# A change to a kernel

A Trainium2 kernel in raw Bass. Each change is traced through the code before it is run; then its result is given, and at the end why.

## The inputs

From the reference program:

~~~python
kernel_name = 'mk_flamingo_gated_d1_seqx_r2_8d81c7'
~~~

The reference program's inputs, by name, type and shape:

~~~text
x: float32 [8, 512, 512]
ctx_1024: float32 [8, 512, 512]
mask_BxS2_ik0: int32 [8, 512]
g_xattn: float32 [1]
g_ffn: float32 [1]
L0_xattn_gamma: float32 [512]
L0_xattn_ctx_gamma: float32 [512]
L0_xattn_Wq: float32 [512, 1024]
L0_xattn_Wkv: float32 [512, 128]
L0_xattn_Wout: float32 [1024, 512]
L0_xattn_Wff1: float32 [512, 4096]
L0_xattn_Wff2: float32 [2048, 512]
L0_ffn_slot_query: float32 [1, 16, 512]
L0_ffn_d_Wq: float32 [512, 512]
L0_ffn_d_Wk: float32 [512, 512]
L0_ffn_d_Wv: float32 [512, 512]
L0_ffn_d_Wo: float32 [512, 512]
L0_ffn_d_bq: float32 [512]
L0_ffn_d_bk: float32 [512]
L0_ffn_d_bv: float32 [512]
L0_ffn_d_bo: float32 [512]
L0_ffn_c_Wq: float32 [512, 512]
L0_ffn_c_Wk: float32 [512, 512]
L0_ffn_c_Wv: float32 [512, 512]
L0_ffn_c_Wo: float32 [512, 512]
L0_ffn_c_bq: float32 [512]
L0_ffn_c_bk: float32 [512]
L0_ffn_c_bv: float32 [512]
L0_ffn_c_bo: float32 [512]
L0_ffn_e_ln_g: float32 [16, 512]
L0_ffn_e_ln_b: float32 [16, 512]
L0_ffn_e_W1: float32 [16, 512, 2048]
L0_ffn_e_b1: float32 [16, 2048]
L0_ffn_e_Wg: float32 [16, 512, 2048]
L0_ffn_e_bg: float32 [16, 2048]
L0_ffn_e_W2: float32 [16, 2048, 512]
L0_ffn_e_b2: float32 [16, 512]
~~~

## The kernel

This version passes the check below. Parts that the changes do not touch are left out, as marked.

~~~python
import concourse.bass as bass
from concourse import mybir
from contextlib import ExitStack
F32 = mybir.dt.float32
F32R = mybir.dt.float32r
I32 = mybir.dt.int32
ALU = mybir.AluOpType
ACT = mybir.ActivationFunctionType
AX = mybir.AxisListType
P = 128
B, S, D = 8, 512, 512
KT = D // P
TT = S // P
H, DH = 16, 64
HP = H // 2
# ... lines 16 to 22 left out
def plain(ap):
    return ap.bitcast(F32)
# ... lines 25 to 39 left out
def rows_mean_var(nc, stats, mean, var, half):
# ... lines 41 to 43 left out
    v.tensor_tensor(mean, col(1), col(4), ALU.add)
    v.tensor_tensor(var, col(2), col(5), ALU.add)
    v.drain()
    v.tensor_scalar(mean, mean, 0.5, None, ALU.mult)
# ... lines 48 to 85 left out
def several_blocks(nc, whole, taken, I, ident, gates, x1_d, x1_out_of_first, x1_stores):
    with ExitStack() as stage:
# ... lines 88 to 98 left out
        ones, bias = mem.sbuf("all_ones", [1, P]), mem.sbuf("all_bias", [1, S])
        mask_i = bias[:, :].bitcast(I32)
# ... lines 101 to 104 left out
        mean, var, spread, rstd = (mem.sbuf(f"all_{n}", [P, 2 * TT]) for n in ("mean", "var", "spread", "rstd"))
# ... lines 106 to 113 left out
        bank = [mem.bank(f"all_bank{i}") for i in range(8)]
# ... lines 115 to 124 left out
        turns = [(i, odd, t) for i in range(HP) for t in range(TT) for odd in range(2)]
# ... lines 126 to 149 left out
        def tensor(pe):
            begin(pe)
            pe.wait_ge(weights_in, 96)
            with pe.Fori(0, B) as b:
                D, A = b * DVE_N, b * ACT_N
# ... lines 155 to 174 left out
                for n, (i, odd, t) in enumerate(turns):
                    if n:
                        after(pe, dve_step, D + (3 + 4 * n))
                    queries = qT[half[odd], i, t * P:(t + 1) * P]
                    nc.tensor.matmul(bank[0][:, :], queries, kk[half[odd], :], start=True, stop=False)
                    nc.tensor.matmul(bank[0][:, :], ones[:, :], bias[:, :], start=False, stop=True).then_inc(pe_step, 1)
# ... lines 181 to 194 left out
        def scalar(act):
            begin(act)
            act.wait_ge(weights_in, 96)
            with act.Fori(0, B) as b:
# ... lines 199 to 210 left out
                for n in range(TURNS):
                    after(act, dve_step, D + (3 + 4 * n + 1))
                    nc.scalar.activation(prob[:, :], bank[0][:, :], ACT.Exp, bias=top[:, 0:1]).then_inc(act_step, 1)
        def vector(dve):
# ... lines 215 to 217 left out
            with dve.Fori(0, B) as b:
                T, A = b * PE_N, b * ACT_N
# ... lines 220 to 222 left out
                nc.vector.tensor_scalar(bias[:, :], mask_i, 0.0, MASKED, ALU.is_equal, ALU.mult)
                nc.vector.drain()
                rows_mean_var(nc, stats[:, :, :], mean[:, :], var[:, :], spread[:, :])
# ... lines 226 to 228 left out
                nc.vector.reciprocal(rstd[:, :], spread[:, :])
                nc.vector.drain()
                for n in range(2 * TT):
                    last = nc.vector.tensor_scalar(rows[:, n, :], rows[:, n, :], mean[:, n:n + 1], rstd[:, n:n + 1], ALU.subtract, ALU.mult)
# ... lines 233 to 235 left out
                for odd in range(2):
                    last = nc.vector.tensor_copy(val[:, :, odd, :], bank[1][:, 0:TT * DH].rearrange("p (j v) -> p j v", j=TT))
                last.then_inc(dve_step, 1)
                with dve.Fori(0, HP * TT) as block:
                    for odd in range(2):
                        after(dve, pe_step, T + block * 6 + (3 + 3 * odd + 1))
# ... lines 242 to 244 left out
                        after(dve, act_step, A + block * 2 + (3 + odd + 1))
# ... lines 246 to 250 left out
                        after(dve, pe_step, T + block * 6 + (3 + 3 * odd + 2))
                        nc.vector.tensor_copy(pT[:, :], bank[1][:, :]).then_inc(dve_step, 1)
                        after(dve, pe_step, T + block * 6 + (3 + 3 * odd + 3))
                        nc.vector.tensor_copy(acc_blocks[half[odd], bass.ds(block, 1), :].rearrange("p o q -> p (o q)"), bank[2][half[odd], 0:P]).then_inc(dve_step, 1)
# ... lines 255 to 259 left out
def cross_attention(nc, whole, taken, I, ident, gates, many, first, x1_d, xnT_d, t_d, PIECES):
    x1_out = whole.enter_context(nc.semaphore("x1_out"))
    several_steps = several_blocks(nc, whole, taken, I, ident, gates, x1_d, x1_out, B * (TT * 16))
    with ExitStack() as stage:
        mem = Memory(nc, stage, whole, taken)
        pair_bank = lambda name: stage.enter_context(nc.psum_tensor(name, [P, 2, 512], F32))
# ... lines 266 to 281 left out
        ROWS = TT + 1
        stats = mem.sbuf("stats", [P, ROWS, 6])
        mv = mem.sbuf("mean_var", [P, ROWS, 2])
        spread, rstd = (mem.sbuf(n, [P, ROWS]) for n in ("spread", "rstd"))
        mean = lambda n: mv[:, n, 0:1]
        mem.sbuf("small_to_next_line", [P, 64 // 4])
        xin = mem.sbuf("xin", [P, TT, D])
# ... lines 289 to 305 left out
        prob_hi = mem.sbuf("prob_hi", [P, 2, S], F32R)
        prob_lo = mem.sbuf("prob_lo", [P, 2, S], F32R)
# ... lines 308 to 313 left out
        SC, MX, OB = (pair_bank(n) for n in ("att_scores", "att_maxima", "att_out"))
        G = [mem.bank(f"att_general{i}") for i in range(2)]
        two = lambda ap: ap.rearrange("p i s -> p (i s)")
        raw_wkv = inv[:, 0, :].rearrange("p (k n) -> p k n", k=KT)
        raw_wq = [two(x_rows[:, 0:2, :]), two(x_rows[:, 2:4, :]), two(wq_place[:, :, :]), two(acc[:, :, :])]
# ... lines 319 to 322 left out
        wo_pairs = lambda t, j: two(t[:, 2 * j:2 * j + 2, :])
# ... lines 324 to 344 left out
        g_ready, g_free = mem.sem("g_ready"), mem.sem("g_free")
        x_hi_done, c_hi_done, q_hi_done, keys_ready = (mem.sem(n) for n in ("x_hi_done", "c_hi_done", "q_hi_done", "keys_ready"))
        max_scores, max_taken, m_turned, m_heads_ready = (mem.sem(n) for n in ("max_scores", "max_taken", "m_turned", "m_heads_ready"))
        scores, hi_probs, probs, low_probs, heads_out, inv_ready, heads_taken, o_done, out_ready, x_added = (
            mem.sem(n) for n in ("scores", "hi_probs", "probs", "low_probs", "heads_out", "inv_ready", "heads_taken", "o_done", "out_ready", "x_added"))
# ... lines 350 to 363 left out
        early = [SC[:, 0, :], SC[:, 1, :], MX[:, 0, :], MX[:, 1, :]]
# ... lines 365 to 367 left out
        bank_of = lambda *what: early[early_bank[what]] if what in early_bank else G[general_bank[what]]
        user_ahead = {what: general[n - 2] for n, what in enumerate(general) if n >= 2} | {what: ("x", 0, early_bank[what]) for what in early_bank if what[0] != "x"}
        late = B - 2
        def out_banks(b):
            return [G[0][:, :], G[1][:, :], MX[:, 0, :], MX[:, 1, :]] if b >= late else [SC[:, 0, :], SC[:, 1, :], MX[:, 0, :], MX[:, 1, :]]
        rows_of = lambda n: slice(0, ROWS) if n > 4 else slice(1, ROWS) if n % 2 else slice(0, 1)
        max_bank = lambda b, i: SC if b == 0 and i % 2 else MX
        max_of = lambda b, i, t: max_bank(b, i)[:, t // 2, t % 2 * 2 * P:(t % 2 + 1) * 2 * P]
        with nc.Block() as block:
            @block.sync
            def _(sp):
# ... lines 379 to 390 left out
                def following(b):
                    if b + 1 < B:
                        sp.wait_ge(g_ready, turned("x", b, KT - 1))
                        sp.dma_start(xin[:, :, :], x_v[b + 1]).then_inc(x_in, 16)
                    if b + 1 < B:
                        sp.wait_ge(g_ready, turned("c", b, 0))
# ... lines 397 to 402 left out
                for t in range(TT):
                    sp.dma_start(xin[:, t, :], x_v[0][:, t, :]).then_inc(first_in[t // 2], 16)
# ... lines 405 to 422 left out
                for b in range(B):
# ... lines 424 to 438 left out
                    if b == late:
                        sp.wait_ge(many_ready, 1)
                        sp_many = sp.value_load(many[0:1, 0:1], min_val=0, max_val=1)
                        sp.wait_ge(g_ready, len(order))
# ... lines 443 to 454 left out
            def _(pe):
                def claim(*what):
                    if what in user_ahead:
                        pe.wait_ge(g_free, turned(*user_ahead[what]))
                    return bank_of(*what)
                def turn_first():
                    for t in range(TT):
                        pe.wait_ge(x_normed, t + 1)
                        for k in range(KT):
                            last = nc.tensor.transpose(bank_of("x", 0, k)[:, t * P:(t + 1) * P], xin[:, t, k * P:(k + 1) * P], ident[:, :])
                            if t == TT - 1:
                                last.then_inc(g_ready, 1)
                def turn_x(b, k):
                    if k == 0:
                        pe.wait_ge(x_normed, TT + b)
                    bank = claim("x", b, k)
                    for t in range(TT):
                        last = nc.tensor.transpose(bank[:, t * P:(t + 1) * P], xin[:, t, k * P:(k + 1) * P], ident[:, :])
                    last.then_inc(g_ready, 1)
                def turn_context(b):
                    pe.wait_ge(c_normed, b + 1)
                    bank = claim("c", b, 0)
                    for k in range(KT):
                        last = nc.tensor.transpose(bank[:, k * P:(k + 1) * P], craw[:, k * P:(k + 1) * P], ident[:, :])
                    last.then_inc(g_ready, 1)
                def keys_values(b):
                    bank = claim("kv", b, 0)
# ... lines 482 to 494 left out
                    last.then_inc(g_ready, 1)
                def queries(b, i):
                    bank = claim("q", b, i)
# ... lines 498 to 501 left out
                    last.then_inc(g_ready, 1)
# ... lines 503 to 507 left out
                def first_queries():
                    for ks in (range(KT - 1), [KT - 1]):
                        for i in range(2):
                            for k in ks:
# ... lines 512 to 517 left out
                                last = query_part(0, i, k, bank_of("q", 0, i))
                            if k == KT - 1:
                                last.then_inc(g_ready, 1)
# ... lines 521 to 525 left out
                        pe.wait_ge(max_taken, i - 1)
                    if i == 0:
                        pe.wait_ge(keys_ready, b + 1)
                        if b >= 2:
                            pe.wait_ge(x_added, (b - 1) * TT)
                    for t in range(TT):
                        rows = slice(t * P, (t + 1) * P)
                        last = nc.tensor.matmul(max_of(b, i, t), q_hi[:, i, rows], k_max[:, :, :].rearrange("p o k -> p (o k)"), start=True, stop=True)
                    last.then_inc(max_scores, 1)
                def turn_maxima(b):
                    pe.wait_ge(max_taken, (b + 1) * HP)
                    if b:
                        pe.wait_ge(heads_taken, b * HP)
                    for t in range(TT):
                        last = nc.tensor.transpose(OB[0:MC, 0, t * P:(t + 1) * P], m_rows[:, t, :], ident[:, :])
                    last.then_inc(m_turned, 1)
                def pair_scores(b, i):
                    pe.wait_ge(g_free, turned("q", b, i))
                    if i == 0:
                        pe.wait_ge(m_heads_ready, b + 1)
# ... lines 546 to 552 stand in the diff
                    for half, odd in zip(halves, range(2)):
                        at = odd * DH + i
                        last = nc.tensor.matmul(SC[:, odd, :], minus[half, at:at + 1].to_broadcast([DH, P]), m_heads[half, :], start=False, stop=True)
                    last.then_inc(scores, 1)
                def pair_out(b, i):
                    hi, lo = v_hi[b % 2], v_lo[b % 2]
                    cols = [slice(DH, 3 * DH), slice(0, P)]
                    pe.wait_ge(hi_probs, b * HP + i + 1)
                    if b or i:
                        pe.wait_ge(heads_taken, b * HP + i)
# ... lines 563 to 570 stand in the diff
                    pe.wait_ge(o_done, b * HP + i + 1)
                    banks = out_banks(b)
                    for t in tiles:
                        if i == 0 and b > late:
                            pe.wait_ge(x_added, late * TT + t + 1)
# ... lines 576 to 582 stand in the diff
                            last = nc.tensor.matmul(banks[t], o[:, i, t * P:(t + 1) * P], w[:, i, :],
                                                    start=i == 0 and n == 0, stop=i == HP - 1 and n == 2)
                        if i == HP - 1:
                            last.then_inc(out_ready, 1)
                def last_outputs(b):
                    pe.wait_ge(o_done, (b + 1) * HP)
                    for t in range(TT):
                        output(b, HP - 2, [t])
                        output(b, HP - 1, [t])
                pe.wait_ge(ident_ready, 1)
                pe.wait_ge(flags_ready, 1)
                nc.tensor.transpose(OB[:, 0, 0:B * TT], bias_rows, ident[0:B * TT, 0:B * TT])
                nc.tensor.matmul(OB[0:1, 1, 0:B * TT], live_col, ident[0:B * TT, 0:B * TT], start=True, stop=True)
                pe.wait_ge(gam_in, 32)
                nc.tensor.transpose(gam_turned, gam_rows, ident[0:2 * KT, 0:2 * KT]).then_inc(flags_turned, 1)
                turn_first()
                pe.wait_ge(flags_ready, 2)
                nc.tensor.matmul(OB[:, 1, 0:B * TT], ones, flat(is_first), start=True, stop=True).then_inc(flags_turned, 1)
                first_queries()
                queries(0, 2)
# ... lines 603 to 663 left out
            def _(act):
                def high_x(b, k):
                    if k == 0 and b:
                        act.wait_ge(xnT_out, b * 32)
                    act.wait_ge(g_ready, turned("x", b, k))
                    nc.scalar.activation(nT_hi[:, k, :], bank_of("x", b, k)[:, :], ACT.Copy, scale=gam[:, 0, k:k + 1]).then_inc(x_hi_done, 1)
                def high_context(b):
                    act.wait_ge(g_ready, turned("c", b, 0))
                    nc.scalar.copy(two(cT_hi[:, :, :]), bank_of("c", b, 0)[:, :]).then_inc(c_hi_done, 1)
                def high_queries(b, i):
                    act.wait_ge(g_ready, turned("q", b, i))
                    nc.scalar.activation(q_hi[:, i, :], bank_of("q", b, i)[:, :], ACT.Copy, scale=q_scale).then_inc(q_hi_done, 1)
                def deviations(n):
                    act.wait_ge(var_ready, n)
                    rows = rows_of(n)
                    nc.scalar.activation(spread[:, rows], spread[:, rows], ACT.Ln)
                    act.drain()
                    nc.scalar.activation(rstd[:, rows], spread[:, rows], ACT.Exp, scale=-0.5).then_inc(rstd_ready, 1)
                def exponentials(b, i):
                    bias = first_bias[:, b:b + 1]
                    act.wait_ge(scores, b * HP + i + 1)
# ... lines 685 to 691 stand in the diff
                        act.wait_ge(heads_taken, b * HP + i - 1)
                    for odd in range(2):
                        nc.scalar.activation(inv[halves[odd], i % 2, :], OB[halves[1 - odd], odd, :], ACT.Ln)
                def inverses(b, i):
                    act.drain()
                    nc.scalar.activation(inv[:, i % 2, :], inv[:, i % 2, :], ACT.Exp, scale=-1.0).then_inc(inv_ready, 1)
                act.dma_start(gam_rows[0:KT, :], I["L0_xattn_gamma"].rearrange("(k p) -> k p", p=P)).then_inc(gam_in, 16)
                act.dma_start(gam_rows[KT:2 * KT, :], I["L0_xattn_ctx_gamma"].rearrange("(k p) -> k p", p=P)).then_inc(gam_in, 16)
                act.dma_start(gates[:, 0:1], I["g_xattn"].unsqueeze(0).to_broadcast([P, 1])).then_inc(gates_in, 16)
                act.dma_start(gates[:, 1:2], I["g_ffn"].unsqueeze(0).to_broadcast([P, 1])).then_inc(gates_in, 16)
                act.wait_ge(gates_in, 32)
                nc.scalar.activation(gates[:, :], gates[:, :], ACT.Tanh)
                act.dma_start(raw_wkv, I["L0_xattn_Wkv"].rearrange("(k p) n -> p k n", p=P)).then_inc(wkv_in, 16)
                nc.scalar.preload_act_table_set("natural_log_exp_and_others")
                def high_wq(k):
                    act.wait_ge(wq_in[k], 16)
                    nc.scalar.copy(wq_hi[:, k, :], raw_wq[k]).then_inc(w_hi_done, 1)
                deviations(1)
                for k in range(KT):
# ... lines 711 to 757 left out
            def _(pool):
# ... lines 759 to 772 left out
                def norm(n):
                    src = craw[:, :] if n == 0 else xin[:, n - 1, :]
                    last = nc.gpsimd.tensor_scalar(src, src, mean(n), rstd[:, n:n + 1], ALU.subtract, ALU.mult)
# ... lines 776 to 815 left out
            def _(dve):
                def row_stats(b, rows):
                    for n in rows:
# ... lines 819 to 824 left out
                        nc.vector.bn_stats(stats[:, n, :], craw[:, :] if n == 0 else xin[:, n - 1, :])
# ... lines 826 to 847 left out
                def low_x(b, k):
                    dve.wait_ge(x_hi_done, b * KT + k + 1)
                    nc.vector.scalar_tensor_tensor(nT_lo[:, k, :], bank_of("x", b, k)[:, :], gam[:, 0, k:k + 1], plain(nT_hi[:, k, :]),
                                                   ALU.mult, ALU.subtract).then_inc(g_free, 1)
                def low_context(b):
                    dve.wait_ge(c_hi_done, b + 1)
                    nc.vector.tensor_tensor(two(cT_lo[:, :, :]), bank_of("c", b, 0)[:, :], two(plain(cT_hi[:, :, :])), ALU.subtract).then_inc(g_free, 1)
                def keys_values(b):
                    dve.wait_ge(g_ready, turned("kv", b, 0))
                    bank, par = bank_of("kv", b, 0), b % 2
# ... lines 858 to 863 left out
                    nc.vector.tensor_tensor(v_lo[par][:, mid], bank[:, P:P + DH], plain(v_hi[par][:, mid]), ALU.subtract).then_inc(g_free, 1)
                    nc.vector.drain()
                    nc.vector.tensor_reduce(k_sum[:, :], plain(k_max[:, 0, :]), AX.X, ALU.add)
                    nc.vector.drain()
                    nc.vector.tensor_tensor(k_sum[:, :], k_sum[:, :], inv_count[:, :], ALU.mult)
                    nc.vector.drain()
                    for half, odd in zip(halves, range(2)):
                        nc.vector.scalar_tensor_tensor(k_max[half, odd, :], dead[half, :], k_sum[half, 0:1], plain(k_max[half, 0, :]), ALU.mult, ALU.add)
                    nc.vector.drain()
                    nc.vector.memset(plain(k_max[halves[1], 0, :]), 0.0).then_inc(keys_ready, 1)
                    nc.vector.drain()
                def low_queries(b, i):
                    dve.wait_ge(q_hi_done, b * HP + i + 1)
                    nc.vector.scalar_tensor_tensor(q_lo[:, i, :], bank_of("q", b, i)[:, :], q_scale, plain(q_hi[:, i, :]),
                                                   ALU.mult, ALU.subtract).then_inc(g_free, 1)
                def maxima(b, i):
                    dve.wait_ge(max_scores, b * HP + i + 1)
                    tops = m_rows[:, :, i:i + DH + 1:DH]
                    nc.vector.tensor_reduce(tops, max_bank(b, i)[:, :, :].rearrange("p h (u o k) -> p (h u) o k", u=2, o=2), AX.X, ALU.max).then_inc(max_taken, 1)
                def maxima_by_head(b):
# ... lines 884 to 891 stand in the diff
                        dve.wait_ge(o_done, b * HP + i - 1)
                    for half, odd in zip(halves, range(2)):
                        last = nc.vector.tensor_tensor(acc[half, i % 2, :], OB[half, odd, :], inv[half, i % 2, :], ALU.mult)
                    last.then_inc(heads_taken, 1)
                def add_rows(b, tiles):
                    dve.wait_ge(xres_in, (b + 1) * (TT * 16))
                    for t in tiles:
                        dve.wait_ge(out_ready, b * TT + t + 1)
                        nc.vector.scalar_tensor_tensor(x_rows[:, t, :], out_banks(b)[t], gates[:, 0:1], x_rows[:, t, :],
                                                       ALU.mult, ALU.add).then_inc(x_added, 1)
                nc.vector.memset(ones, 1.0)
                def split_wq(k):
                    dve.wait_ge(w_hi_done, k + 1)
                    nc.vector.tensor_tensor(wq_lo[:, k, :], raw_wq[k], plain(wq_hi[:, k, :]), ALU.subtract).then_inc(wq_lo_dve, 1)
                dve.wait_ge(masks_in, 16)
                nc.vector.tensor_scalar(bias_rows, mask_rows, 0.0, MASKED, ALU.is_equal, ALU.mult)
                for j in range(TT):
                    nc.vector.memset(from_end[:, :, j:j + 1], float(TT - j))
                nc.vector.drain()
# ... lines 911 to 934 left out
                for t in range(TT):
                    nc.vector.tensor_scalar(xin[:, t, :], xin[:, t, :], mean(1 + t), rstd[:, 1 + t:2 + t], ALU.subtract, ALU.mult).then_inc(x_normed, 1)
# ... lines 937 to 952 left out
                nc.vector.tensor_scalar(craw[:, :], craw[:, :], mean(0), rstd[:, 0:1], ALU.subtract, ALU.mult).then_inc(c_normed, 1)
# ... lines 954 to 1035 left out
        self.nc, self.I, self.xnT_d = nc, I, xnT_d
# ... lines 1037 to 1059 left out
def feed_forward(nc, whole, taken, I, gates, early, turned_place, x_stats, load_slot, x1_begun, x1_d, xnT_d, t_d, made_pieces):
    with ExitStack() as stage:
# ... lines 1062 to 1087 left out
        DN = [mem.bank(f"ff_down{i}") for i in range(2)]
# ... lines 1089 to 1247 left out
        def tensor(pe, slot):
# ... lines 1249 to 1257 left out
            def plain_group(n):
                X, Y, Z = UP[3 * n:3 * n + 3]
                W = w1_of(n)
                A = [[W[:, :, 0, :], W[:, :, 1, :]], [a21[:, n, :, :], W[:, :, 6, :]]]
                pe.wait_ge(first_lo, 3 * (n + 1))
                for j, (b, arrival) in enumerate(((early.b11, factor_in[A11_B11]), (early.b21, factor_in[A12_B21]))):
                    pe.wait_ge(arrival, 16)
                    one = multiply(Y, A[0][j], b, j == 0, j == 1)
                    two = multiply(X, A[1][j], b, j == 0, j == 1)
                one.then_inc(product[A12_B21], 1)
                two.then_inc(product[A22_T4], 1)
                for j, (b, arrival) in enumerate(((early.b12, early.b12_in), (factor[S4_B22], factor_in[S4_B22]))):
                    pe.wait_ge(arrival, 16)
                    one = multiply(Z, A[0][j], b, j == 0, j == 1)
                    two = multiply(DN[n % 2], A[1][j], b, j == 0, j == 1)
                one.then_inc(product[S4_B22], 1)
                two.then_inc(product[S3_T3], 1)
# ... lines 1275 to 1609 left out
def slot_places(nc, stack, low_bytes):
# ... lines 1611 to 1613 left out
    xin = sbuf("y_xin", [P, TT, D])
# ... lines 1615 to 1617 left out
    return w, xin, vectors
# ... lines 1619 to 1628 left out
def slot_attention(nc, whole, I, ident, x_stats, slot_w, weights_in, wo_in, xin, x_in, vectors, small_in, ff, x1_stored, ff_down, low_bytes, o2T, hT, x1_d, yT_d):
    with ExitStack() as stage:
# ... lines 1631 to 1647 left out
        mean, var, rstd, half = (mem.sbuf(f"y_{n}", [P, B * TT]) for n in ("mean", "var", "rstd", "half"))
# ... lines 1649 to 1658 left out
        A = [mem.sbuf(f"A_{part}", [P, KT, HS], F32R) for part in ("hi", "lo")]
# ... lines 1660 to 1684 left out
        G = [mem.bank(f"slot_general{i}") for i in range(6)]
        SC = [mem.bank(f"slot_scores{i}") for i in range(2)]
        w1_in, wg_in, w2_in = ([mem.sem(f"e_{n}_in{i}") for i in range(2)] for n in ("w1", "wg", "w2"))
        gains_in, bias_in = mem.sem("d_gains_in"), mem.sem("e_bias_in")
        y_ready, yn_hi_done, yn_lo_done, *yT_out = (mem.sem(f"d_{n}") for n in ("y_ready", "yn_hi", "yn_lo", "yT_hi_out", "yT_lo_out"))
        g_ready, g_hi, g_free = (mem.sem(f"d_{n}") for n in ("g_ready", "g_hi", "g_free"))
# ... lines 1691 to 1695 left out
        KEPT = {what: n + 1 for n, what in enumerate(
            ["first_variances", "sqT", "qT", "q_diag", *(f"A_lo{g}" for g in range(CH)), "shift", "other_variances", "oT", "o1", "last_variance", "h_in"])}
        order = [("y", 0, k) for k in range(KT)]
        for b in range(B):
            order += [("z", b - 1, 0)] if b >= 1 else []
            order += [("y", b + 1, k) for k in range(KT)] if b + 1 < B else []
            order += [("z", b - 1, 1)] if b >= 1 else []
            order += [("p", b, i) for i in range(2)]
        order += [("z", B - 1, i) for i in range(2)]
        use = {what: n for n, what in enumerate(order)}
        bank_at = lambda n: n % len(G)
        bank_of = lambda *what: G[bank_at(use[what])]
        done = lambda *what: use[what] + 1
        splits = [what for what in order if what[0] in "yp"]
        split_done = {what: n + 1 for n, what in enumerate(splits)}
        heads = lambda t, g: t.rearrange("p k (c g s) -> p g k c s", c=KT, g=CH)[:, g]
        small = lambda bank: bank[:, 0:KT * KT * NS].rearrange("p (k c s) -> p k c s", k=KT, c=KT)
        flat = lambda t, i: t[:, 2 * i:2 * i + 2, :].rearrange("p t n -> p (t n)")
        EARLY = 2 * TT
# ... lines 1715 to 1721 stand in the diff
                sp.wait_ge(g_hi, split_done["y", b, KT - 1])
                sp.dma_start(yT_d[0][b], plain(yT[0][:, :, :])).then_inc(yT_out[0], 16)
                sp.wait_ge(g_free, done("y", b, KT - 1))
                sp.dma_start(yT_d[1][b], plain(yT[1][:, :, :])).then_inc(yT_out[1], 16)
            x_out, all_stores = x1_stored
            keep(0)
            sp.dma_start(bv_col[:, :], I["L0_ffn_d_bv"].rearrange("(k p) -> p k", p=P), allow_slow_non_contiguous=True).then_inc(gains_in, 16)
            for i in range(2):
# ... lines 1730 to 1739 stand in the diff
                if b < 4:
                    load_w2_part(sp, second_w2, I["L0_ffn_e_W2"][1], b, w2_in[1])
                if b == 4:
                    load_w2_part(sp, first_w2, I["L0_ffn_e_W2"][0], 2, w2_in[0])
                if b == 1:
                    sp.wait_ge(built, BUILT[f"A{CH - 1}"])
                    load_w1_part(sp, first_w1, I["L0_ffn_e_W1"][0], 1, w1_in[0])
                    sp.dma_start(b2[:, :], I["L0_ffn_e_b2"]).then_inc(gains_in, 16)
                    sp.dma_start(bo_rows[:, :], I["L0_ffn_d_bo"].unsqueeze(0).to_broadcast([P, D])).then_inc(gains_in, 16)
                if b == 2:
                    for to, name in ((o1, "slot_query"), (e_gain, "e_ln_g"), (e_shift, "e_ln_b")):
                        rows = I[f"L0_ffn_{name}"]
                        rows = rows if name == "slot_query" else rows.unsqueeze(0)
                        sp.dma_start(to[:, :], rows.to_broadcast([B, NS, D])).then_inc(gains_in, 16)
            sp.wait_ge(scored, B * 2)
            load_w1_part(sp, first_w1, I["L0_ffn_e_W1"][0], 0, w1_in[0])
            for part in range(2):
                sp.wait_ge(yT_out[part], B * 16)
                load_w2_part(sp, first_w2, I["L0_ffn_e_W2"][0], part, w2_in[0])
            sp.wait_ge(yn_lo_done, B)
            load_w1_part(sp, first_w1, I["L0_ffn_e_W1"][0], 2, w1_in[0])
            sp.wait_ge(g_ready, done("z", B - 2, 1))
            for k in (0, 2):
                load_w1_part(sp, first_wg, I["L0_ffn_e_Wg"][0], k, wg_in[0])
            sp.wait_ge(g_ready, done("z", B - 1, 1))
            for n, rows in enumerate(bias_rows):
                sp.dma_start(rows, I["L0_ffn_e_" + ("b1", "bg")[n]]).then_inc(bias_in, 16)
            for k in (1, 3):
                load_w1_part(sp, first_wg, I["L0_ffn_e_Wg"][0], k, wg_in[0])
            sp.wait_ge(g_ready, len(order))
            load_w2_part(sp, first_w2, I["L0_ffn_e_W2"][0], 3, w2_in[0])
            sp.wait_ge(built, BUILT["slots_out"])
            load_w1(sp, second_wg, I["L0_ffn_e_Wg"][1], wg_in[1])
            load_w1_part(sp, second_w1, I["L0_ffn_e_W1"][1], 0, w1_in[1])
        def claim(pe, *what):
            n = use[what]
            if n >= len(G):
                pe.wait_ge(g_free, n - len(G) + 1)
            elif bank_at(n) < CH:
                pe.wait_ge(kept, KEPT[f"A_lo{bank_at(n)}"])
            else:
# ... lines 1781 to 1792 stand in the diff
                last = nc.tensor.transpose(G[4][:, k * NS:(k + 1) * NS], sq[:, k * P:(k + 1) * P], ident[0:NS, 0:NS])
            last.then_inc(built, 1)
            pe.wait_ge(weights_in, 32)
            for c in range(KT):
                for k in range(KT):
                    last = nc.tensor.transpose(G[c][:, k * P:(k + 1) * P], wk[:, k, c * P:(c + 1) * P], ident[:, :])
                last.then_inc(built, 1)
        def make_queries(pe):
            pe.wait_ge(kept, KEPT["sqT"])
            for c in range(KT):
                for k in range(KT):
                    last = nc.tensor.matmul(G[5][:, c * NS:(c + 1) * NS], wq[:, k, c * P:(c + 1) * P], sqT[:, k, :], start=k == 0, stop=k == KT - 1)
            last.then_inc(built, 1)
        def make_products(pe):
            pe.wait_ge(copied, COPIED[f"wkT{KT - 1}"])
            pe.wait_ge(kept, KEPT["qT"])
            for c in range(KT):
                for k in range(KT):
                    for g in range(CH):
# ... lines 1812 to 1823 left out
        def tensor(pe):
            def score(b):
# ... lines 1826 to 1830 left out
                for i in range(2):
                    n = 0
                    for k in range(KT):
                        for a, m in products([t[:, k, i * P:(i + 1) * P] for t in A], [t[:, k, :] for t in yT]):
                            last = nc.tensor.matmul(SC[i][:, :], a, m, start=n == 0, stop=n == 3 * KT - 1)
                            n += 1
                    last.then_inc(scored, 1)
            def turn_probs(b):
                pe.wait_ge(scaled, b + 1)
                for j in range(2):
                    bank = claim(pe, "p", b, j)
# ... lines 1842 to 1845 left out
                    last.then_inc(g_ready, 1)
            def sums(b, j):
                pe.wait_ge(g_free, done("p", b, 1))
                pe.wait_ge(yn_lo_done, b + 1)
                bank = claim(pe, "z", b, j)
# ... lines 1851 to 1857 left out
                last.then_inc(g_ready, 1)
# ... lines 1859 to 1884 left out
            for k in range(KT):
                nc.tensor.matmul(G[1][:, k * P:(k + 1) * P], o1[:, k * P:(k + 1) * P], ident[:, :], start=True, stop=False)
                last = nc.tensor.matmul(G[1][:, k * P:(k + 1) * P], b2[:, k * P:(k + 1) * P], every[:, :], start=False, stop=True)
            last.then_inc(built, 1)
            pe.wait_ge(kept, KEPT["h_in"])
            for k in range(KT):
                last = nc.tensor.transpose(G[3][:, k * P:(k + 1) * P], h_in[:, :].rearrange("r (p k) -> r k p", k=KT)[:, k, :], ident[:, :])
            last.then_inc(built, 1)
        def first_copies(act):
            nc.scalar.preload_act_table_set("natural_log_exp_and_others")
            act.wait_ge(kept, KEPT["first_variances"])
            nc.scalar.activation(rstd[:, 0:EARLY], var[:, 0:EARLY], ACT.Ln)
            act.drain()
            nc.scalar.activation(rstd[:, 0:EARLY], rstd[:, 0:EARLY], ACT.Exp, scale=-0.5).then_inc(copied, 1)
            for c in range(KT):
                act.wait_ge(built, BUILT[f"w_turned{c}"])
                nc.scalar.copy(wkT[:, c, :], G[c][:, :]).then_inc(copied, 1)
            for g in range(CH):
                act.wait_ge(built, BUILT[f"A{g}"])
                nc.scalar.copy(heads(A[0], g), small(G[g])).then_inc(copied, 1)
# ... lines 1905 to 1911 stand in the diff
        def row_copies(act, b):
            if b:
                act.wait_ge(yT_out[0], b * 16)
                act.wait_ge(scored, b * 2)
            for k in range(KT):
                act.wait_ge(g_ready, done("y", b, k))
                nc.scalar.copy(yT[0][:, k, :], bank_of("y", b, k)[:, :]).then_inc(g_hi, 1)
        def scalar(act):
            def probs(b):
                for i in range(2):
                    act.wait_ge(g_ready, done("p", b, i))
                    nc.scalar.copy(flat(pT[0], i), bank_of("p", b, i)[:, :]).then_inc(g_hi, 1)
            def exp(b):
                act.wait_ge(nb_ready, b + 1)
                for i in range(2):
                    nc.scalar.activation(prob[:, i, :], SC[i][:, :], ACT.Exp, bias=nb[:, i:i + 1], accum_out=total[:, i:i + 1]).then_inc(exps, 1)
            act.wait_ge(kept, KEPT["other_variances"])
            nc.scalar.activation(rstd[:, EARLY:], var[:, EARLY:], ACT.Ln)
            act.drain()
            nc.scalar.activation(rstd[:, EARLY:], rstd[:, EARLY:], ACT.Exp, scale=-0.5).then_inc(copied, 1)
            for b in range(B):
# ... lines 1933 to 1936 left out
                probs(b)
# ... lines 1938 to 1940 left out
            nc.scalar.activation(last_rstd, last_rstd, ACT.Exp, scale=-0.5).then_inc(copied, 1)
# ... lines 1942 to 1946 left out
                nc.gpsimd.tensor_tensor(yn[1][:, b % 2], y[:, :, :], plain(yn[0][:, b % 2]), ALU.subtract).then_inc(yn_lo_done, 1)
            pool.wait_ge(gains_in, 6 * 16)
            nc.gpsimd.tensor_tensor(o1[:, :], o1[:, :], bo_rows[:, :], ALU.add).then_inc(yn_lo_done, 1)
        def statistics(first, last):
            part = slice(first, last)
            rows_mean_var(nc, x_stats[:, part, :], mean[:, part], var[:, part], half[:, part])
            nc.vector.tensor_scalar(var[:, part], var[:, part], EPS, None, ALU.add).then_inc(kept, 1)
        def refine(r, variance, scratch):
            nc.vector.tensor_tensor(scratch, variance, r, ALU.mult)
            nc.vector.drain()
            nc.vector.tensor_tensor(scratch, scratch, r, ALU.mult)
            nc.vector.drain()
            nc.vector.tensor_scalar(scratch, scratch, -0.5, 1.5, ALU.mult, ALU.add)
            nc.vector.drain()
            nc.vector.tensor_tensor(r, r, scratch, ALU.mult)
            nc.vector.drain()
        def norm(dve, b):
            dve.wait_ge(x_in, b * 16 + 16)
            if b:
# ... lines 1966 to 1973 stand in the diff
            for k in range(KT):
                dve.wait_ge(g_hi, split_done["y", b, k])
                nc.vector.tensor_tensor(yT[1][:, k, :], bank_of("y", b, k)[:, :], plain(yT[0][:, k, :]), ALU.subtract).then_inc(g_free, 1)
        def first_statistics(dve):
            nc.vector.tensor_reduce(own_rows[:, :], ident[:, :].rearrange("p (g r) -> p g r", g=CH), AX.X, ALU.add)
            nc.vector.tensor_copy(every[:, :].rearrange("p (b s) -> p b s", b=B), ident[0:NS, 0:NS].unsqueeze(1).to_broadcast([NS, B, NS]))
            statistics(0, EARLY)
            dve.wait_ge(built, BUILT["slot_queries_turned"])
            nc.vector.tensor_copy(sqT[:, :, :].rearrange("p k s -> p (k s)"), G[4][:, 0:KT * NS]).then_inc(kept, 1)
        def keep_queries(dve):
            dve.wait_ge(built, BUILT["q"])
            for c in range(KT):
                last = nc.vector.tensor_scalar(qT[:, c, :], G[5][:, c * NS:(c + 1) * NS], bq_col[:, c:c + 1], SD ** -0.5, ALU.add, ALU.mult)
            last.then_inc(kept, 1)
            nc.vector.drain()
            nc.vector.tensor_tensor(q_diag[:, :, :, :], qT[:, :, :].unsqueeze(2).to_broadcast([P, KT, CH, NS]),
                                    own_rows[:, :].unsqueeze(1).unsqueeze(3).to_broadcast([P, KT, CH, NS]), ALU.mult).then_inc(kept, 1)
            dve.wait_ge(copied, COPIED["first_rstd"])
            refine(rstd[:, 0:EARLY], var[:, 0:EARLY], half[:, 0:EARLY])
# ... lines 1993 to 2001 left out
        def vector(dve):
            def prob_lows(b):
                for i in range(2):
                    dve.wait_ge(g_hi, split_done["p", b, i])
                    nc.vector.tensor_tensor(flat(pT[1], i), bank_of("p", b, i)[:, :], plain(flat(pT[0], i)), ALU.subtract).then_inc(g_free, 1)
            def maxima(b):
                for i in range(2):
                    dve.wait_ge(scored, b * 2 + i + 1)
                    nc.vector.tensor_reduce(top[:, i:i + 1], SC[i][:, :], AX.X, ALU.max)
# ... lines 2011 to 2021 left out
            def sums(b, j):
                dve.wait_ge(g_ready, done("z", b, j))
                nc.vector.tensor_copy(zT[:, 2 * j:2 * j + 2, :, b, :], bank_of("z", b, j)[:, :].rearrange("p (k h s) -> p k h s", k=2, h=SH)).then_inc(g_free, 1)
            statistics(EARLY, B * TT)
            norm(dve, 1)
            for b in range(B):
                maxima(b)
                if b == 0:
                    dve.wait_ge(copied, COPIED["other_rstd"])
                    refine(rstd[:, EARLY:], var[:, EARLY:], half[:, EARLY:])
# ... lines 2032 to 2102 left out
def experts(nc, whole, I, ident, hT, o2T, early_w, w1_in, wg_in, w2_in, bias_rows, bias_in):
    with ExitStack() as stage:
# ... lines 2105 to 2119 left out
        with nc.sbuf_tensor("c_wqT", [P, KT, D], F32) as wqT:
            pass
        mem.sbuf("w1_1_place", [P, KT, FF])
        with nc.sbuf_tensor("c_lent", [P, 4, KT, D], F32) as lent:
# ... lines 2124 to 2137 left out
        h_ready, u_ready, g_ready, u_taken, g_taken, turned, pre_ready, silu_ready, ug_ready = (
            mem.sem(f"e_{n}") for n in ("h_ready", "u_ready", "g_ready", "u_taken", "g_taken", "turned", "pre_ready",
# ... lines 2140 to 2159 left out
        with nc.Block() as block:
            @block.sync
            def _(sp):
# ... lines 2163 to 2166 left out
                with sp.Fori(1, E // 2) as turn:
                    for i in range(2):
# ... lines 2169 to 2171 left out
                        sp.wait_ge(g_ready, turn * 2 + (i - 1))
                        load_w1(sp, wg[i], of(I["L0_ffn_e_Wg"], e), wg_in[i])
                sp.wait_ge(g_ready, E - 1)
# ... lines 2175 to 2191 left out
            def _(pe):
                def grow(e, i, between=None):
                    pe.wait_ge(h_ready, e + 1)
                    for bank, w, arrival, value, taken, ready in ((UP[0], w1[i], w1_in[i], in_parts(e, i), u_taken, u_ready),
                                                                  (UP[1], wg[i], wg_in[i], arrived(e, i) + 48 * (1 - i), g_taken, g_ready)):
# ... lines 2197 to 2292 left out
            def _(dve):
# ... lines 2294 to 2296 left out
                def start(e, i):
                    dve.wait_ge(g_ready, e + 1)
# ... lines 2299 to 2342 left out
def token_attention(nc, whole, I, ident, gates, low_bytes, early_weights, o2T, bo_place, x1_d, yT_d, out):
    lent, wo, wqT, bias, wk_in, wv_in, wo_in, c_small_in = early_weights
    wk, wv = (lent[:, i, :, :] for i in (1, 2))
    with ExitStack() as stage:
# ... lines 2347 to 2351 left out
        PB = TT // 2
# ... lines 2353 to 2381 left out
        SC = [mem.bank(f"c_scores{i}") for i in range(PB)]
        TB = [mem.bank(f"c_turned{i}") for i in range(PB)]
        OB = [mem.bank(f"c_out{i}") for i in range(TT)]
# ... lines 2385 to 2390 left out
        spare, every_bank = [*TB, *OB], [*TB, *OB, *SC]
# ... lines 2392 to 2415 left out
        turned_bank = lambda b, j: (SC if b == B - 1 else TB)[j]
        def arrived(b, size):
            return (b // 2 + 1) * size
        with nc.Block() as block:
# ... lines 2420 to 2454 left out
            def _(pe):
                def claim(*what):
                    u = unit[what]
                    users = [n for n in range(u) if bank_at[n] == bank_at[u]]
                    if users:
                        pe.wait_ge(*freed(units[users[-1]]))
                    return of_bank(*what)
                def keys(k):
                    banks = [claim("wk", k, g) for g in range(CH)]
# ... lines 2464 to 2469 left out
                def values(b):
                    banks = [claim("vw", b, t) for t in range(HT)]
# ... lines 2472 to 2480 left out
                def scores(b):
                    pe.wait_ge(yT_in[b % 2], arrived(b, 32))
                    for j in range(PB):
                        if b:
                            pe.wait_ge(sc_taken, (b - 1) * PB + j + 1)
                        for t in range(2):
                            n = 0
                            tok = (2 * j + t) * P
                            for k in range(KT):
                                for a, w in products([y[:, k, tok:tok + P] for y in yT[b % 2]], [w[:, k, b, :] for w in WK]):
                                    last = nc.tensor.matmul(SC[j][:, t * HS:(t + 1) * HS], a, w, start=n == 0, stop=n == 3 * KT - 1)
# ... lines 2492 to 2525 left out
                bank = claim("k")
# ... lines 2527 to 2532 left out
                banks = [claim("bk", g) for g in range(CH)]
                for c in range(KT):
                    for g in range(CH):
                        rows = slice(g * SD, (g + 1) * SD)
                        last = nc.tensor.matmul(banks[g][:, c * P:(c + 1) * P], bias["q"][rows, c:c + 1].to_broadcast([SD, P]), kT[rows, c, :], start=True, stop=True)
# ... lines 2538 to 2542 left out
                bank = claim("v")
# ... lines 2544 to 2568 left out
            def _(act):
                def exp(b):
                    for j in range(PB):
                        act.wait_ge(shifted, b * PB + j + 1)
                        nc.scalar.activation(prob[b % 2][:, j, :, :], prob[b % 2][:, j, :, :], ACT.Exp).then_inc(exps, 1)
# ... lines 2574 to 2612 left out
            def _(pool):
                pool.wait_ge(w_free, dve_done["v",])
                for odd in range(2):
                    last = nc.gpsimd.tensor_tensor(v_pairs[:, :, :, odd, :].rearrange("p k b s -> p (k b) s"), v_biased[:, :, :].rearrange("p k (b s) -> p (k b) s", b=B),
                                                   odd_rows[:, odd:odd + 1].unsqueeze(2).to_broadcast([P, KT * B, NS]), ALU.mult)
# ... lines 2618 to 2625 left out
            def _(dve):
                by_head = lambda j, i: prob[i][:, j, :, :].rearrange("p t (h s) -> p (t h) s", s=NS)
                per_slot = lambda a: a.unsqueeze(2).to_broadcast([P, 2 * SH, NS])
                def shift(b):
                    if b >= 2:
                        dve.wait_ge(turned, (b - 1) * PB)
                    for j in range(PB):
                        dve.wait_ge(scored, b * PB + j + 1)
                        nc.vector.tensor_tensor(prob[b % 2][:, j, :, :], SC[j][:, :].rearrange("p (t n) -> p t n", t=2),
# ... lines 2635 to 2674 left out
                for c in range(KT):
                    last = nc.vector.tensor_scalar(kT[:, c, :], of_bank("k")[:, c * P:(c + 1) * P], bias["k"][:, c:c + 1], SD ** -0.5, ALU.add, ALU.mult)
# ... lines 2677 to 2684 left out
                nc.vector.tensor_tensor(v_biased[:, :, :], of_bank("v")[:, :].rearrange("p (k n) -> p k n", k=KT),
                                        bias["v"][:, :].unsqueeze(2).to_broadcast([P, KT, P]), ALU.add).then_inc(w_free, 1)
# ... lines 2687 to 2765 left out
    arrays, I = {}, {}
# ... lines 2767 to 2769 left out
        I[name] = nc.dram_tensor(f"in_{name}", a.shape, mybir.dt.from_np(a.dtype), kind="ExternalInput").ap()
# ... lines 2771 to 2773 left out
~~~

## The check

Each version is built for the chip and then run in the instruction-level simulator with its race detector on. The run must end, and the outputs must be finite and agree with the reference within bounds. A version can fail by a data race, a semaphore race, a deadlock, NaN or inf, wrong values, a read of memory that it has not written, or a refusal by the build. The simulator fills memory that was never written with NaN and refuses most reads of bytes that still belong to an earlier tile.

## Change 1, to the kernel above

~~~diff
--- before.py
+++ after.py
@@ -546,7 +546,7 @@
                         if 1 <= b <= late:
                             pe.wait_ge(x_added, (b - 1) * TT + 2)
                     if b or i:
-                        pe.wait_ge(low_probs, b * HP + i)
+                        pe.wait_ge(low_probs, 2 * (b * HP + i))
                     for n, (kk, q) in enumerate(products((k_hi[b % 2], k_lo[b % 2]), (q_hi, q_lo))):
                         for half, odd in zip(halves, range(2)):
                             nc.tensor.matmul(SC[:, odd, :], kk[half, :], q[half, i, :], start=n == 0, stop=False)
@@ -563,8 +563,8 @@
                     for odd in range(2):
                         nc.tensor.matmul(OB[:, odd, :], hi[:, cols[odd]], prob_hi[:, odd, :], start=True, stop=False)
                         nc.tensor.matmul(OB[:, odd, :], lo[:, cols[odd]], prob_hi[:, odd, :], start=False, stop=False)
-                    pe.wait_ge(low_probs, b * HP + i + 1)
                     for odd in range(2):
+                        pe.wait_ge(low_probs, 2 * (b * HP + i) + odd + 1)
                         last = nc.tensor.matmul(OB[:, odd, :], hi[:, cols[odd]], prob_lo[:, odd, :], start=False, stop=True)
                     last.then_inc(heads_out, 1)
                 def output(b, i, tiles=range(TT)):
@@ -576,7 +576,7 @@
                         if i == 0 and t == 0 and b == late:
                             pe.wait_ge(g_free, len(order))
                         if i == 0 and t == 0 and b < late:
-                            pe.wait_ge(low_probs, (b + 1) * HP)
+                            pe.wait_ge(low_probs, 2 * (b + 1) * HP)
                         if i == 0 and t == 2 and b <= late:
                             pe.wait_ge(max_taken, (b + 2) * HP)
                         for n, (o, w) in enumerate(products((oT_hi, oT_lo), (wo_hi, wo_lo))):
@@ -685,7 +685,9 @@
                     if b or i:
                         act.wait_ge(heads_out, b * HP + i)
                     nc.scalar.activation(two(prob_hi[:, :, :]), two(SC[:, :, :]), ACT.Exp, bias=bias).then_inc(hi_probs, 1)
-                    nc.scalar.activation(two(SC[:, :, :]), two(SC[:, :, :]), ACT.Exp, bias=bias).then_inc(probs, 1)
+                    act.drain()
+                    for odd in range(2):
+                        nc.scalar.activation(SC[:, odd, :], SC[:, odd, :], ACT.Exp, bias=bias).then_inc(probs, 1)
                 def logarithms(b, i):
                     act.wait_ge(heads_out, b * HP + i + 1)
                     if b * HP + i >= 2:
@@ -884,8 +886,9 @@
                     dve.wait_ge(m_turned, b + 1)
                     nc.vector.tensor_copy(m_heads[0:MC, :], OB[0:MC, 0, :]).then_inc(m_heads_ready, 1)
                 def low_probs_of(b, i):
-                    dve.wait_ge(probs, b * HP + i + 1)
-                    nc.vector.tensor_tensor(two(prob_lo[:, :, :]), two(SC[:, :, :]), two(plain(prob_hi[:, :, :])), ALU.subtract).then_inc(low_probs, 1)
+                    for odd in range(2):
+                        dve.wait_ge(probs, 2 * (b * HP + i) + odd + 1)
+                        nc.vector.tensor_tensor(prob_lo[:, odd, :], SC[:, odd, :], plain(prob_hi[:, odd, :]), ALU.subtract).then_inc(low_probs, 1)
                 def normalise(b, i):
                     dve.wait_ge(inv_ready, b * HP + i + 1)
                     if b * HP + i >= 2:
@@ -1715,7 +1718,7 @@
         def load_rows(sp, b):
             sp.dma_start(xin[:, :, :], x_v[b]).then_inc(x_in, 16)
         def second_rows(sp):
-            sp.wait_ge(y_ready, 1)
+            sp.wait_ge(y_ready, TT)
             load_rows(sp, 1)
         def sync(sp):
             def keep(b):
@@ -1730,10 +1733,10 @@
                 sp.wait_ge(x_out[i], all_stores)
             for b in range(B):
                 if b + 2 < B:
-                    sp.wait_ge(y_ready, b + 2)
+                    sp.wait_ge(y_ready, (b + 2) * TT)
                     load_rows(sp, b + 2)
                 if b == B - 2:
-                    sp.wait_ge(y_ready, B)
+                    sp.wait_ge(y_ready, B * TT)
                     load_w1_part(sp, first_w1, I["L0_ffn_e_W1"][0], 3, w1_in[0])
                 if b + 1 < B:
                     keep(b + 1)
@@ -1781,12 +1784,13 @@
                 pe.wait_ge(kept, KEPT["shift"])
             return bank_of(*what)
         def turn_rows(pe, b):
-            pe.wait_ge(y_ready, b + 1)
-            for k in range(KT):
-                bank = claim(pe, "y", b, k)
-                for t in range(TT):
+            for t in range(TT):
+                pe.wait_ge(y_ready, b * TT + t + 1)
+                for k in range(KT):
+                    bank = bank_of("y", b, k) if t else claim(pe, "y", b, k)
                     last = nc.tensor.transpose(bank[:, t * P:(t + 1) * P], y[:, t, k * P:(k + 1) * P], ident[:, :])
-                last.then_inc(g_ready, 1)
+                    if t == TT - 1:
+                        last.then_inc(g_ready, 1)
         def turn_weights(pe):
             pe.wait_ge(small_in, 48)
             for k in range(KT):
@@ -1905,7 +1909,7 @@
             values(act, 0)
             row_copies(act, 0)
         def values(act, b):
-            act.wait_ge(y_ready, b + 1)
+            act.wait_ge(y_ready, (b + 1) * TT)
             if b >= 2:
                 act.wait_ge(g_ready, done("z", b - 2, 1))
             nc.scalar.copy(yn[0][:, b % 2], y[:, :, :]).then_inc(yn_hi_done, 1)
@@ -1966,8 +1970,7 @@
                 dve.wait_ge(yn_lo_done, b)
             for t in range(TT):
                 n = b * TT + t
-                last = nc.vector.tensor_scalar(y[:, t, :], xin[:, t, :], mean[:, n:n + 1], rstd[:, n:n + 1], ALU.subtract, ALU.mult)
-            last.then_inc(y_ready, 1)
+                nc.vector.tensor_scalar(y[:, t, :], xin[:, t, :], mean[:, n:n + 1], rstd[:, n:n + 1], ALU.subtract, ALU.mult).then_inc(y_ready, 1)
         def row_lows(dve, b):
             if b:
                 dve.wait_ge(yT_out[1], b * 16)
~~~

### Trace

1. Hunks in order.
   - `pair_scores`: the `low_probs` wait becomes `2 * (b * HP + i)`.
   - `pair_out`: the one `low_probs` wait moves inside the `odd` loop. It touches OB banks and `prob_lo`.
   - `output`: the wait becomes `2 * (b + 1) * HP`, ahead of output into SC.
   - `exponentials`: adds `act.drain()` and splits the in-place Exp on SC into two banks, with two `probs` increments.
   - `low_probs_of`: two subtractions, two `low_probs` increments.
   - `second_rows`, `load_rows` and the W1 part load: `y_ready` thresholds times TT = 4.
   - `turn_rows`: the `t` loop goes outside the `k` loop, claims happen only at t = 0, and G banks are filled across k.
   - `values`: threshold `(b + 1) * TT`.
   - `norm`: `y_ready` is incremented once per row tile.

2. Counts of `probs` and `low_probs`, with HP = 8 and n = b*8 + i.
   - Turn n = 0: ACT raises `probs` to 1, then 2. DVE waits for 1 and 2, and raises `low_probs` to 1 and 2. PE waits for 1 before odd 0 and 2 before odd 1.
   - Turn n = 27: DVE waits for 55 and 56, and PE's `2*27 + odd + 1` gives 55 and 56.
   - Turn n = 63 ends at 128.
   - `pair_scores` at n waits for 2n, which is both halves of turn n-1.
   - `output` for b = 3 waits for `2 * 4 * 8` = 64, which is both halves of n = 31.
   - Every printed threshold agrees, and each semaphore has one incrementing engine.

3. Does DVE reading SC while ACT still writes SC collide in PSUM? `pair_bank` gives `[P, 2, 512]` F32, so each `odd` slice is 2048 bytes. Each is the target of single 512-column matmuls, so each slice is one bank. ACT's second Exp writes `SC[:, 1, :]` while DVE reads `SC[:, 0, :]`. The Trainium skill's PSUM page forbids two engines on the same bank and quadrant, and states that different banks run clean. DVE touches bank 1 only after `probs` reaches 2n+2, carried by the very Exp that writes it.

4. Could the in-place Exp overwrite scores that the first Exp still reads? The first activation reads both SC banks into `prob_hi`. The new `act.drain()` stands before the first in-place write, and a drain waits for the engine to go idle. The same drain means `prob_hi` is complete before any `probs` increment, so DVE's `plain(prob_hi[:, odd, :])` is written data.

5. Could `prob_lo[:, 0, :]` be overwritten while PE reads turn n-1? ACT waits `heads_out, b * HP + i` before the `prob_hi` activation of turn n. That increment sits on the last matmul of `pair_out` n-1, and matmuls complete in program order. DVE's write follows `probs` 2n+1, which comes after that wait. The order is transitive and closed. The same wait protects `prob_hi`.

6. Accumulation in `pair_out`. Groups are open at the same time in `OB[:, 0, :]` and `OB[:, 1, :]`, which are separate banks. Each starts with `start=True`, and the final matmul for each still carries `stop=True`. The wait between the two final matmuls does not alter flags. `heads_out` is on the odd 1 matmul, the last in program order.

7. Does a wait cycle appear here? PE for turn n, odd 1, needs the second DVE subtraction. That needs ACT's second Exp, whose own waits in `exponentials` are `scores` of turn n and `heads_out` of turn n-1. Nothing between the two ACT halves or the two DVE halves waits on PE. No cycle.

8. Operand legality. The ACT Exp goes fp32 PSUM to fp32 PSUM, and the DVE subtraction takes one PSUM input and one SBUF input. Both are allowed, and 4-byte alignment holds.

9. `y_ready` counts. `norm(0)` gives 1 to 4, `norm(1)` 5 to 8, and `norm(7)` ends at 32.
   - `second_rows` waits for 4, after all of `xin` for b = 0 has been read.
   - The load for b + 2 waits for `(b + 2) * 4`: at b = 0 that is 8, the end of `norm(1)`; at b = 5 it is 28, the end of `norm(6)`.
   - `B * TT` = 32 is the final one.
   - `values` at b waits for 4(b+1), and it reads all of `y`.
   - `turn_rows` at b = 3, t = 2 waits for 15, which is exactly tile 2 of b = 3.

10. `turn_rows` now holds four claimed banks before finishing any. Can that deadlock? `claim` waits `g_free, n - 6 + 1`, for user n-6. For the four y's starting at n0, the highest user required is n0+3-6 = n0-3, which precedes the group.
    - b = 1: n = 4 to 7. n = 6 and 7 need `g_free` 1 and 2, from `row_lows` of b = 0.
    - b = 2: order gives p0 at 8 and 9, z at 10, y at 11 to 14. n = 14 needs `g_free` 9, which is user 8, the first p of b = 0.
    - b = 3: y at 19 to 22 needs up to user 16, the first p of b = 1.

    No group needs its own member freed. `g_free` is counted in `order`, so the DVE frees these users before reaching this group's lows. The full middle of the DVE loop is left out, but the needed users come earlier in that order.

11. Can four banks alias? Consecutive n modulo 6 gives distinct banks, for example 11 to 14 in banks 5, 0, 1, 2. `bank_of` at t > 0 returns the same bank as the claim.

12. First trip, b = 0: users 0 to 3 wait on `kept` through `claim` at t = 0, before any transpose into that bank. Later tiles use the same banks, so the missing claim at t = 1 to 3 drops nothing.

13. Are results complete when `g_ready` rises? The increments are on t = 3, k = 0..3, in that order. In-order PE completion puts t = 0..2 of each bank before them. ACT's `done("y", b, k)` counts remain n+1. The tiles occupy disjoint 128-column ranges and nothing accumulates, so clearing written bits costs no data.

14. Could `norm(b)` overwrite `y` while PE still transposes b-1? The visible wait in `norm` is `yn_lo_done, b`, covering the value readers. For PE, `row_lows(b-1)` waits on `g_hi` of k = 3, which needs `g_ready` after the last transpose. For b = 1 the call order is `first_statistics`, then the left-out part, then `norm(dve, 1)`. The exact placement for later b is left out. The new `g_ready` for k = 3 still means all sixteen transposes, so that chain is not weakened.

15. Race between DVE writing `y[:, t+1, :]` and PE reading `y[:, t, :]`: disjoint bytes, each tile covered by its own increment.

16. Left-out lines could hold other waits on `low_probs`, `probs` or `y_ready`. None is printed with an old count, and no verdict can rest on them.

17. Weighing: no printed line gives a fault. The riskiest new access is DVE reading `SC[:, 0, :]` beside ACT writing `SC[:, 1, :]`, closed by the bank split and `dve.wait_ge(probs, 2 * (b * HP + i) + odd + 1)`. Next is the four-bank claim, closed by `g_free, n - len(G) + 1` reaching only user n0-3. The forecast is a pass.

Verdict before the run: it passes the check (chance of passing: 88 in 100).

### Result

The version passed the check.

## Why change 1 passed

A near version failed with a data race:

~~~text
RaceCondition: Single-core race (core 0)
WRITE(y_xin) without proper synchronization with prior op READ(y_xin) which is DVE instruction #1706, but this WRITE is only synchronized with DVE instructions through #1704. The current op is SDMA packets on HWDGE queue of SP (qSPDynamicHW) engines 0,1,2,3,4,5,6,7,8,9,10,11,12,13,14,15 (#535 on engine 0).
[cut]
~~~

From that version to this one:

~~~diff
--- before.py
+++ after.py
@@ -1719,5 +1719,5 @@
             sp.dma_start(xin[:, :, :], x_v[b]).then_inc(x_in, 16)
         def second_rows(sp):
-            sp.wait_ge(y_ready, 1)
+            sp.wait_ge(y_ready, TT)
             load_rows(sp, 1)
         def sync(sp):
@@ -1734,8 +1734,8 @@
             for b in range(B):
                 if b + 2 < B:
-                    sp.wait_ge(y_ready, b + 2)
+                    sp.wait_ge(y_ready, (b + 2) * TT)
                     load_rows(sp, b + 2)
                 if b == B - 2:
-                    sp.wait_ge(y_ready, B)
+                    sp.wait_ge(y_ready, B * TT)
                     load_w1_part(sp, first_w1, I["L0_ffn_e_W1"][0], 3, w1_in[0])
                 if b + 1 < B:
~~~

`norm` now increments `y_ready` after each of its four row tiles, so every consumer of a whole batch must count in fours. The easiest break is the reload of `xin`, a single buffer: `load_rows` overwrites all of it while DVE may still be reading later tiles.

The lines that keep it right are `sp.wait_ge(y_ready, TT)` in `second_rows` and `sp.wait_ge(y_ready, (b + 2) * TT)` in `sync`. Batch 1 is loaded at 4. At b = 0 the next load waits for 8, and at b = 5 for 28, the end of `norm(6)`. Each value is the last tile read of the batch being replaced.

The near version kept `1` and `b + 2`. The value 1 is now the first tile of batch 0, and 2 its second. The simulator reported an SP-queue DMA write of `y_xin`, ordered only through DVE #1704, against the DVE read #1706. That pair fits such an early load, most likely of batch 1 or 2; the message does not name the batch.

Before the change, the one increment stood on the last tile, so the old counts covered all four reads. The rule comes from the code's counts and the race message. The Trainium skill's DMA page adds that semaphore waits happen on the issuing sequencer, so SP's wait is what holds the write back. No chip run was made.

The trace in hindsight. The forecast was right. Step 9 decided the part the near version tests: thresholds 4, 8, 28 and 32 recount correctly against `norm`. Steps 2 to 5 close the split of `probs` and `low_probs`, 128 increments each, and steps 10 to 13 close the four-bank claim, whose furthest need is user n0-3. Step 14 rested partly on left-out placement of later `norm` calls, and step 10 on the left-out middle of the DVE loop; the pass shows no simulator failure there. Step 16's doubt about unseen waits with an old count is likewise met by the pass, in the simulator only. The closing ranking named the SC split and the claims as riskiest and left out the `xin` reload, although step 9 had checked it.

To carry over. When an increment moves from once per batch to once per tile, recount every wait on that semaphore, above all those of a DMA queue that refills the buffer the tiles are read from.
